# A change to a kernel

A Trainium2 kernel in raw Bass. Each change is traced through the code before it is run; then its result is given, and at the end why.

## The inputs

From the reference program:

~~~python
kernel_name = 'mk_prb_d2_jaxref_r4_11d51d'
~~~

The reference program's inputs, by name, type and shape:

~~~text
L0_attn_x: float32 [4, 1024, 256]
L0_attn_Wq: float32 [256, 256]
L0_attn_Wk: float32 [256, 256]
L0_attn_Wv: float32 [256, 256]
L0_attn_Wfc: float32 [256, 256]
L0_attn_bfc: float32 [256]
L0_attn_gamma: float32 [256]
L0_attn_beta: float32 [256]
L0_ffn_W1: float32 [256, 1024]
L0_ffn_b1: float32 [1024]
L0_ffn_W2: float32 [1024, 256]
L0_ffn_b2: float32 [256]
L1_attn_ln1_w: float32 [256]
L1_attn_ln1_b: float32 [256]
L1_attn_Wqk: float32 [64, 256]
L1_attn_bqk: float32 [64]
L1_attn_Wv: float32 [512, 256]
L1_attn_bv: float32 [512]
L1_attn_Wg: float32 [512, 256]
L1_attn_bg: float32 [512]
L1_attn_Wo: float32 [256, 512]
L1_attn_bo: float32 [256]
L1_attn_ln2_w: float32 [256]
L1_attn_ln2_b: float32 [256]
L1_attn_gamma: float32 [4, 64]
L1_attn_beta: float32 [4, 64]
L1_attn_pos_emb: float32 [65]
L1_ffn_Wg: float32 [8, 256]
L1_ffn_W1: float32 [8, 512, 256]
L1_ffn_b1: float32 [8, 512]
L1_ffn_A1: float32 [8, 16, 256]
L1_ffn_B1: float32 [8, 512, 16]
L1_ffn_W2: float32 [8, 256, 512]
L1_ffn_b2: float32 [8, 256]
L1_ffn_A2: float32 [8, 16, 512]
L1_ffn_B2: float32 [8, 256, 16]
L1_ffn_W3: float32 [8, 512, 256]
L1_ffn_b3: float32 [8, 512]
L1_ffn_A3: float32 [8, 16, 256]
L1_ffn_B3: float32 [8, 512, 16]
~~~

## The kernel

This version passes the check below. Parts that the changes do not touch are left out, as marked.

~~~python
import numpy as np
import concourse.bass as bass
from concourse import mybir
from contextlib import ExitStack
F32 = mybir.dt.float32
I32 = mybir.dt.int32
F32R = mybir.dt.float32r
ALU = mybir.AluOpType
ACT = mybir.ActivationFunctionType
AX = mybir.AxisListType
P = 128
BATCH, SEQ, DIM = 4, 1024, 256
# ... lines 13 to 15 left out
DC = DIM // P
INTER = 1024
IC = INTER // P
E, HID, R, TOPK = 8, 512, 16, 2
HC = HID // P
EXPERT = 3 * DC * HID
# ... lines 22 to 27 stand in the diff
SLOTS = SLOTS_T * P
EPS = 1e-5
# ... lines 30 to 32 left out
for _name, _length in (("L1_attn_bv", H1), ("L1_attn_bqk", QK), ("L1_attn_bo", DIM), ("L1_attn_ln2_w", DIM),
                       ("L1_attn_ln2_b", DIM), ("L1_attn_gamma", 4 * QK), ("L1_attn_beta", 4 * QK)):
# ... lines 35 to 46 stand in the diff
"""
def units_of_batch():
    return [(kind, int(n)) for kind, n in (u.split(":") for u in LAYER0_UNITS.split())]
def hold(engine, passed, semaphore, value):
    engine.wait_ge(semaphore, value)
    engine.sem_inc(passed, 1)
def t_uses(unit):
# ... lines 54 to 60 stand in the diff
        return n // 4 + 1
    return 1 if kind in ("XT", "PT", "VV", "LT", "EL") else 0
def normed_rows(order):
    out = []
    for at, (kind, n) in enumerate(order):
        if kind == "AV":
            out.append(("attn", n))
        elif kind in ("W2", "FC") and ("FC" if kind == "W2" else "W2", n) in order[:at]:
# ... lines 69 to 72 left out
def numbered(order, uses):
    at, out = 0, {}
# ... lines 75 to 78 left out
def build(nc, io, out):
    ctx = ExitStack()
    def sb(name, shape, dt=F32, at=ctx):
        return at.enter_context(nc.sbuf_tensor(name, shape, dt))
    def sem(name):
        return ctx.enter_context(nc.semaphore(name))
    with ctx:
        bank = [ctx.enter_context(nc.psum_tensor(f"bank{i}", [P, 512], F32)) for i in range(4, 8)]
        wide = [ctx.enter_context(nc.psum_tensor(f"wide{i}", [P, 1024], F32)) for i in range(2)]
# ... lines 88 to 90 left out
            "ident": sb("ident", [P, P]),
            "varn": sb("xn1_var", [P, TILES]),
        }
        scr = {
# ... lines 95 to 99 left out
            "experts": nc.dram_tensor("experts_scratch", [E, P, 2, EXPERT], F32).ap(),
# ... lines 101 to 104 left out
            "wv1": sb("wv1", [P, DC, H1]), "wg1": sb("wg1", [P, DC, H1]), "wqk1": sb("wqk1", [P, DC, QK]),
            "wo1": sb("wo1", [P, EC, DIM]), "rout": sb("router", [P, DC, E]),
            "cols1": sb("cols1", [P, 8]),
            "rows1": sb("rows1", [P, ROWS1_N]),
            "same": sb("same_group", [P, P]), "bias": sb("distance_bias", [P, P]),
# ... lines 110 to 120 left out
        with ExitStack() as held:
            keep["experts"] = sb("expert_ring", [P, 2, 2, EXPERT], F32R, held)
            keep["expert_bias"] = sb("expert_bias", [P, 2, BIASES], F32, held)
            keep["expert_in"] = [held.enter_context(nc.semaphore(f"expert_in{i}")) for i in range(2)]
# ... lines 125 to 128 left out
def layer0(nc, io, keep, scr, psum):
    ctx = ExitStack()
    def sb(name, shape, dt=F32):
        return ctx.enter_context(nc.sbuf_tensor(name, shape, dt))
    def sem(name):
        return ctx.enter_context(nc.semaphore(name))
# ... lines 135 to 139 left out
    T, G, S = psum["T"], psum["G"], psum["S"]
    ident = keep["ident"]
    with ctx:
# ... lines 143 to 157 left out
        hid = sb("hid", [P, 2, 512])
        xn1 = sb("xn1", [P, TPB, DIM])
# ... lines 160 to 171 stand in the diff
        mv = sb("mv", [P, TPB, 2])
        ve = sb("ve", [P, TPB])
# ... lines 174 to 187 left out
        rinv = sb("rinv", [P, 2])
        prob = xp
# ... lines 190 to 197 stand in the diff
        attn_w_in, ffn_w_in, const_in = sem("attn_weights_in"), sem("ffn_weights_in"), sem("consts_in")
        x_in, x1_stored, xn1_stored = sem("x_in"), sem("x1_stored"), sem("xn1_stored")
        matrix_in = [sem(f"matrix_in{i}") for i in range(2)]
# ... lines 201 to 207 stand in the diff
        t_done, g_done = [[sem(f"{n}_done{i}") for i in range(2)] for n in ("transposes", "product")]
        t_taken, g_taken = [[sem(f"{n}_taken{i}") for i in range(2)] for n in ("transposes", "product")]
# ... lines 210 to 229 left out
        def taken_t(b, u, k=0):
            i, n = t_use(b, u, k, 1)
            return t_taken[i], n
        def taken_g(b, u):
            i, n = g_use(b, u, 1)
            return g_taken[i], n
# ... lines 236 to 238 left out
        def x_half(b):
            return xb[:, bass.ds(b % 2, 1), :, :].rearrange("p o t d -> p (o t) d")
        def fold_part(n, part):
            return folds[:, part, (n % 2) * 512:(n % 2 + 1) * 512]
# ... lines 243 to 260 stand in the diff
                sp.wait_ge(matrix_ready, 12 * b + 2 * j + 2 + 2)
                sp.dma_start(scr["experts"][bass.ds(e, 1), :, :, 2 * HID * m:2 * HID * (m + 1)].rearrange("e p h n -> (e p) h n"),
                             folds[:].bitcast(F32)).then_inc(matrix_out, 16)
            def store(b):
                sp.wait_ge(var1_ready, TPB * b + TPB)
                sp.dma_start(x1_b[bass.ds(b, 1)].rearrange("o p t d -> p (o t) d"), x_half(b)).then_inc(x1_stored, 16)
                sp.wait_ge(xn1_ready, TPB * b + TPB)
# ... lines 268 to 275 stand in the diff
            sp.dma_start(rows[:, 0, :], io["L0_attn_bfc"].to_broadcast([P, DIM])).then_inc(const_in, 16)
            sp.dma_start(rows[:, 1, :], io["L0_ffn_b2"].to_broadcast([P, DIM])).then_inc(const_in, 16)
            sp.dma_start(mask[:], io["causal"]).then_inc(const_in, 16)
            sp.dma_start(w10, io["L0_ffn_W1"].rearrange("(c p) k -> p c k", p=P)).then_inc(ffn_w_in, 16)
# ... lines 280 to 287 stand in the diff
            def batch(b, last):
                if not last:
                    sp.wait_ge(var_ready, b + 1)
# ... lines 291 to 297 stand in the diff
                for j in range(6):
                    if not last or j < 4:
                        sp.wait_ge(*taken_g(b, ("EP", 2 * j + 1)))
# ... lines 301 to 309 left out
            sp.wait_ge(x1_stored, 16 * BATCH + 16)
            sp.wait_ge(xn1_stored, 16 * BATCH + 16)
# ... lines 312 to 340 stand in the diff
            pool.wait_ge(ffn_high, 2)
            tt(w2[:, 1, :, :], w20, w2[:, 0, :, :], ALU.subtract).then_inc(ffn_split, 1)
# ... lines 343 to 349 stand in the diff
                    pool.wait_ge(xn_ready, TPB * b + t + 1)
                    xs = xb[:, bass.ds(b % 2, 1), t, :].rearrange("p o d -> p (o d)")
                    tt(xs, xs, crow[:], ALU.add).then_inc(bias_added, 1)
                for kind, n in normed_rows(ORDER):
                    if kind == "attn":
                        pool.wait_ge(avar_ready, TPB * b + n + 1)
                        tt(rsa[:, n % 2:n % 2 + 1], vea[:, n % 2:n % 2 + 1], half[:, 0:1], ALU.pow).then_inc(arstd_ready, 1)
                        if n == 0 and last:
                            pool.wait_ge(x1_stored, 16 * BATCH)
                            nc.gpsimd.memset(xb[:, BATCH % 2, :, :], 0.0).then_inc(half_ready, 1)
                        if n == 5 and not last:
                            rstd(b + 1)
                        if n < 6:
                            for k in (2 * n, 2 * n + 1):
                                pool.wait_ge(*is_high(b, ("EL", k)))
                                tt(fold_part(k, 1), fold[:, k % 2, :], fold_part(k, 0), ALU.subtract).then_inc(matrix_ready, 1)
# ... lines 366 to 370 left out
            pool.sem_inc(matrix_ready, 2)
# ... lines 372 to 375 left out
        def _(pe):
            mm, tr = nc.tensor.matmul, nc.tensor.transpose
            def times(o, stationary, moving, first, last):
                for q, (i, j) in enumerate(((0, 0), (0, 1), (1, 0))):
# ... lines 380 to 391 stand in the diff
                              start=(kc == 0), stop=(kc == DC - 1))
            last.then_inc(pre_done, 1)
            pe.wait_ge(const_in, 96)
            pe.wait_ge(beta_spread, 1)
            for c in range(DC):
                last = mm(G[1][:, 0:DIM], beta_rows[:, c, :], wfc0[:, c, :], start=(c == 0), stop=(c == DC - 1))
            last.then_inc(pre_done, 1)
            pe.wait_ge(wqk_split, 1)
            with pe.Fori(0, BATCH) as b:
                def t_bank(u, k=0):
                    i, n = t_use(b, u, k, 0)
                    pe.wait_ge(t_taken[i], n)
                    return T[i], t_done[i]
                def g_bank(u):
                    i, n = g_use(b, u, 0)
                    pe.wait_ge(g_taken[i], n)
                    return G[i], g_done[i]
                for u in ORDER:
                    kind, n = u
                    if kind == "XT":
                        pe.wait_ge(xn_ready, TPB * b + 2 * n + 2)
                        o, done = t_bank(u)
# ... lines 414 to 416 left out
                        last.then_inc(done, 1)
                    elif kind == "PT":
                        c2, h = n // 2, n % 2
                        pe.wait_ge(*taken_t(b, ("XT", 2 * h + 1)))
                        o, done = g_bank(u)
# ... lines 422 to 425 left out
                    elif kind == "VV":
# ... lines 427 to 429 left out
                        o, done = g_bank(u)
# ... lines 431 to 448 left out
                    elif kind == "TP":
                        pe.wait_ge(probs_ready, TPB * b + n + 1 + 2)
                        for k in range(n // 4 + 1):
                            o, done = t_bank(u, k)
# ... lines 453 to 455 left out
                    elif kind == "AV":
# ... lines 457 to 460 left out
                        o, done = g_bank(u)
                        for m in range(n + 1):
                            last = times(o[:, 0:DIM], lambda i: prT[:, i, m, :], lambda i: v[:, i, m, :], m == 0, m == n)
                        last.then_inc(done, 1)
                    elif kind == "LT":
                        pe.wait_ge(ln_ready, TPB * b + n + 1)
                        o, done = t_bank(u)
                        for c in range(DC):
                            last = tr(o[:, c * P:(c + 1) * P], res[:, c * P:(c + 1) * P], ident[:])
                        last.then_inc(done, 1)
                    elif kind == "FC":
                        pe.wait_ge(*taken_t(b, ("LT", n)))
                        o, done = g_bank(u)
# ... lines 474 to 476 left out
                        last.then_inc(done, 1)
                    elif kind == "W1":
# ... lines 479 to 481 left out
                        o, done = g_bank(u)
# ... lines 483 to 485 left out
                        last.then_inc(done, 1)
                    elif kind == "W2":
                        h, t = n // 4, n % 4
                        pe.wait_ge(hid_low, 2 * IC * b + IC * (h + 1) + 2)
                        o, done = g_bank(u)
                        for c in range(IC):
# ... lines 492 to 533 stand in the diff
            copy(w1[:, 0, :, :], w10).then_inc(ffn_high, 1)
            copy(w2[:, 0, :, :], w20).then_inc(ffn_high, 1)
            act.sem_inc(probs_ready, 2)
            for i in range(2):
                act.sem_inc(t_taken[i], 1)
                act.sem_inc(g_taken[i], 1)
            act.wait_ge(const_in, 96)
            with act.Fori(0, BATCH) as b:
                def bank(u, k=0, g=False):
                    i, n = g_use(b, u, 0) if g else t_use(b, u, k, 0)
                    act.wait_ge((g_done if g else t_done)[i], n)
                    return (G if g else T)[i]
# ... lines 546 to 550 left out
                for u in ORDER:
                    kind, n = u
                    if kind == "XT":
                        copy(xnT[:, 0, :, 2 * n * P:(2 * n + 2) * P],
                             bank(u)[:].rearrange("p (c t) -> p c t", c=DC)).then_inc(high_ready, 1)
                    elif kind == "PT":
                        copy(pT[:, 0, n // 2, (n % 2) * 512:(n % 2 + 1) * 512], bank(u, g=True)[:]).then_inc(high_ready, 1)
                    elif kind == "VV":
                        copy(v[:, 0, 2 * n:2 * n + 2, :].rearrange("p t d -> p (t d)"), bank(u, g=True)[:]).then_inc(high_ready, 1)
# ... lines 560 to 563 left out
                    elif kind == "TP":
                        for k in range(n // 4 + 1):
                            m0, m1 = 4 * k, min(n + 1, 4 * k + 4)
                            copy(prT[:, 0, m0:m1, :].rearrange("p m q -> p (m q)"),
                                 bank(u, k)[:, 0:(m1 - m0) * P]).then_inc(high_ready, 1)
                    elif kind == "LT":
                        copy(lnT[:, 0, :], bank(u)[:, 0:DIM]).then_inc(high_ready, 1)
                    elif kind == "W1":
                        o, bias = bank(u, g=True), cols[:, 4 + n % IC:5 + n % IC]
# ... lines 573 to 584 stand in the diff
                            act.wait_ge(matrix_out, 16 * (6 * b + n // 2 + 1))
                        copy(fold_part(n, 0), fold[:, n % 2, :]).then_inc(high_ready, 1)
        @block.vector
        def _(dve):
            tt, ts = nc.vector.tensor_tensor, nc.vector.tensor_scalar
            steps = [0]
            def own(ins, b=None):
                steps[0] += 1
                ins.then_inc(v_step, 1)
                hold(dve, v_held, v_step, steps[0] if b is None else VPRE - 2 + VN * b + steps[0])
# ... lines 595 to 598 left out
            def variances(b, last):
# ... lines 600 to 603 left out
                ts(ve[:], mv[:, :, 1], EPS, None, ALU.add).then_inc(var_ready, 1)
            def normalise(nb, tiles):
                dve.wait_ge(rstd_ready, nb + 1)
                for t in tiles:
                    ts(xn[:, t, :], xb[:, bass.ds(nb % 2, 1), t, :].rearrange("p o d -> p (o d)"), mv[:, t, 0:1],
                       rs[:, t:t + 1], ALU.subtract, ALU.mult).then_inc(xn_ready, 1)
# ... lines 610 to 613 left out
            dve.wait_ge(attn_w_in, 48)
# ... lines 615 to 641 left out
            def batch(b, first_batch, last_batch):
# ... lines 643 to 645 left out
                def low(parts, o, u, k=0, g=False):
# ... lines 647 to 656 left out
                for u in ORDER:
# ... lines 658 to 677 left out
                    elif kind == "AV":
# ... lines 679 to 681 left out
                        nc.vector.scalar_tensor_tensor(out=res[:], in0=o[:, 0:DIM], scalar=rinv[:, i:i + 1],
                                                       in1=v[:, 0, n, :], op0=ALU.mult, op1=ALU.add).then_inc(taken_g(b, u)[0], 1)
# ... lines 684 to 687 left out
                        ts(vea[:, i:i + 1], mva[:, i, 1:2], EPS, None, ALU.add).then_inc(avar_ready, 1)
                        dve.wait_ge(arstd_ready, TPB * b + n + 1)
                        ts(res[:], res[:], mva[:, i, 0:1], rsa[:, i:i + 1], ALU.subtract, ALU.mult).then_inc(ln_ready, 1)
# ... lines 691 to 699 left out
                    elif kind in ("W2", "FC"):
# ... lines 701 to 703 left out
                        if second:
                            dve.wait_ge(*taken_g(b, other))
                        else:
                            dve.wait_ge(bias_added, TPB * b + n + 1)
                        tt(x_tile(n), x_tile(n), o[:, 0:DIM], ALU.add).then_inc(taken_g(b, u)[0], 1)
                        if second:
                            hold(dve, v_held, *taken_g(b, u))
                            x1_whole(n)
                    elif kind == "W1":
                        dve.wait_ge(*taken_g(b, u))
# ... lines 714 to 721 stand in the diff
                    if not last_batch and u == ("W2", 4):
                        normalise(b + 1, range(4, TPB))
                    if u == ("W2", 5):
                        for t in range(4):
                            normalise1(b, t)
                    if u == ("W2", 6):
                        normalise1(b, 4)
                    if u == ("W2", 7):
# ... lines 730 to 736 left out
            dve.sem_inc(hid_low, 2)
# ... lines 738 to 741 left out
def route(nc, io, keep, scr, psum):
    ctx = ExitStack()
    def sb(name, shape, dt=F32):
        return ctx.enter_context(nc.sbuf_tensor(name, shape, dt))
    def sem(name):
        return ctx.enter_context(nc.semaphore(name))
    T, S = psum["T"], psum["S"]
    CNT = psum["G"][0]
    ident = keep["ident"]
# ... lines 751 to 758 stand in the diff
        xt = sb("xt", [P, 2, TPB, DIM])
        xT = sb("xT", [P, 2, 2, DC, P])
# ... lines 761 to 763 left out
        before, ones, iota8, iotaT = (sb("before", [P, P]), sb("ones", [P, P]), sb("iota8", [P, E]),
                                      sb("iotaT", [P, SLOTS_T]))
        first, second, both = (sb(n, [P, TILES, E]) for n in ("chosen1", "chosen2", "chosen"))
# ... lines 767 to 777 left out
        last_rank = sb("last_rank", [P, 1])
        slotf = sb("slotf", [P, TOPK, TILES])
# ... lines 780 to 787 stand in the diff
                                                    sem("gates_ready"))
        v_step, varn_ready, r2_ready = sem("route_step"), sem("xn1_var_ready"), sem("r2_ready")
        half = sb("half2", [P, TILES])
        scaled, bias_ready = sem("band_scaled"), sem("distance_bias_ready")
        block = ctx.enter_context(nc.Block())
# ... lines 793 to 804 stand in the diff
                sp.dma_start(row[:, a[0]:a[0] + a[1]], io[name].to_broadcast([P, a[1]])).then_inc(r_in, 16)
            for n, t in (("before", before), ("ones", ones), ("iota8", iota8), ("iotaT", iotaT)):
# ... lines 807 to 810 left out
            sp.dma_start(posb[:], io["L1_attn_pos_emb"].to_broadcast([P, 2 * MAXREL + 1])).then_inc(c_in, 16)
# ... lines 812 to 818 left out
        def _(pool):
# ... lines 820 to 828 left out
            while terms > 1:
                pool.wait_ge(scaled, MAXREL + k)
                terms, k = terms // 2, k + 1
                tt(band[:, 1:terms + 1, :], band[:, 1:terms + 1, :], band[:, terms + 1:2 * terms + 1, :], ALU.add).then_inc(scaled, 1)
            pool.wait_ge(scaled, MAXREL + k)
            tt(keep["bias"][:], band[:, 0, :], band[:, 1, :], ALU.add).then_inc(bias_ready, 1)
        def logit_bank(n):
            return S[n // 2 % 2][:, n % 2 * 512:n % 2 * 512 + 2 * E]
        def logits_of(pe, n):
# ... lines 838 to 840 left out
            for t in range(2):
                for c in range(DC):
                    last = nc.tensor.matmul(logit_bank(n)[:, t * E:(t + 1) * E], xT[:, n % 2, t, c, :],
                                            rout[:, c, :], start=(c == 0), stop=(c == DC - 1))
            last.then_inc(l_done, 1)
        @block.tensor
# ... lines 847 to 874 stand in the diff
            for c in range(DC):
                mm(S[0][:, 512:512 + QK], spread[:, c, :], wqk1[:, c, :], start=(c == 0), stop=(c == DC - 1))
            for e in range(EC):
                for c in range(DC):
                    last = mm(S[1][:, e:e + 1], wg1[:, c, e * P:(e + 1) * P], cols[:, 2 + c:3 + c],
                              start=(c == 0), stop=(c == DC - 1))
            last.then_inc(rowprod, 1)
            pe.wait_ge(folded, 1)
# ... lines 883 to 899 left out
            mm(CNT[:, 0:TILES * E], before[:], bo, start=True, stop=True)
            mm(CNT[:, TILES * E:2 * TILES * E], ones[:], bo, start=True, stop=True).then_inc(counted, 1)
        @block.scalar
# ... lines 903 to 922 stand in the diff
                    act.wait_ge(l_done, n - 1)
                copy(xT[:, n % 2, :, :, :].rearrange("p t c q -> p (t c q)"), T[n % 2][:]).then_inc(t_taken, 1)
# ... lines 925 to 929 left out
        def _(dve):
            steps = [0]
            tt, ts = nc.vector.tensor_tensor, nc.vector.tensor_scalar
            def own(ins):
                steps[0] += 1
                ins.then_inc(v_step, 1)
                dve.wait_ge(v_step, steps[0])
            ts(keep["varn"][:], keep["varn"][:], EPS, None, ALU.add).then_inc(varn_ready, 1)
# ... lines 938 to 940 left out
            last.then_inc(spread_ready, 1)
            dve.wait_ge(rowprod, 1)
# ... lines 943 to 945 left out
            tt(cols[:, 4:8], cols[:, 4:8], S[1][:, 0:EC], ALU.add).then_inc(folded, 1)
# ... lines 947 to 1037 left out
class Products:
# ... lines 1039 to 1041 left out
        self.n, self.banks, self.done, self.sems = len(self.order), banks, done, taken
        self.at = {u: i for i, u in enumerate(self.order)}
        self.who = {u: taker[u[0]] for u in self.order}
        self.count = {e: sum(w == e for w in self.who.values()) for e in taken}
    def bank(self, u):
        return self.at[u] % self.banks
# ... lines 1048 to 1060 left out
def attention(nc, io, keep, scr, psum, b0, out):
# ... lines 1062 to 1064 left out
    def sb(name, shape, dt=F32):
        return ctx.enter_context(nc.sbuf_tensor(name + tag, shape, dt))
    def sem(name):
        return ctx.enter_context(nc.semaphore(name + tag))
# ... lines 1069 to 1071 left out
    T = psum["T"]
    banks = [psum["G"][0][:], psum["G"][1][:]] + [w[:, k:k + 512] for w in psum["S"] for k in (0, 512)]
    ident, wv1, wg1, wqk1, wo1 = (keep[n] for n in ("ident", "wv1", "wg1", "wqk1", "wo1"))
    cols, rows, rope = keep["cols1"], keep["rows1"], keep["rope"]
    def row(name):
        at, n = ROWS1[name]
        return rows[:, at:at + n]
    with ctx:
# ... lines 1080 to 1108 left out
        v_step, v_held, half_ready = sem("vector_step"), keep["held"]["vector"], sem("half_ready")
# ... lines 1110 to 1198 left out
        def _(pe):
            mm, tr = nc.tensor.matmul, nc.tensor.transpose
            with pe.Fori(0, NB) as b:
                def t_bank(un):
                    n = T_AT[un]
                    hold(pe, pe_held, t_taken, T_N * b + n + 1)
                    return T[n % 2]
                def taken_t(un):
                    return t_taken, T_N * b + T_AT[un] + 1 + 2
                for un in ORDER:
# ... lines 1209 to 1243 left out
                    elif kind == "AT":
# ... lines 1245 to 1247 left out
                        for t in range(4):
                            at = slice((4 * n + t) * P, (4 * n + t + 1) * P)
# ... lines 1250 to 1272 left out
        def _(act):
            def copy(o, i, scale=1.0):
                return nc.scalar.activation(o, i, ACT.Copy, scale=scale)
# ... lines 1276 to 1315 left out
        def _(dve):
            steps = [0]
            tt, ts, stt = nc.vector.tensor_tensor, nc.vector.tensor_scalar, nc.vector.scalar_tensor_tensor
            V_N = VB[last_half]
            def own(ins):
                steps[0] += 1
                ins.then_inc(v_step, 1)
                hold(dve, v_held, v_step, V_N * b + steps[0])
# ... lines 1324 to 1415 left out
def load_expert(pool, io, keep, scr, j):
    arrived = keep["expert_in"][j % 2]
# ... lines 1418 to 1422 left out
def moe(nc, io, keep, scr, psum):
    ctx = ExitStack()
    def sb(name, shape, dt=F32):
        return ctx.enter_context(nc.sbuf_tensor(name, shape, dt))
    def sem(name):
        return ctx.enter_context(nc.semaphore(name))
    B = psum["T"] + psum["G"]
    W = [w[:, k:k + 512] for w in psum["S"] for k in (0, 512)]
    T = B[0:2]
    YB = [B[2][:, 0:DIM], B[3][:, 0:DIM]]
    H = [(W[0], W[1]), (W[2], W[3])]
    ident, experts, table = keep["ident"], keep["experts"], keep["tile_rank"]
# ... lines 1435 to 1438 left out
    with ctx:
# ... lines 1440 to 1496 left out
        def _(pe):
            mm, tr = nc.tensor.matmul, nc.tensor.transpose
# ... lines 1499 to 1504 left out
            def times(o, parts, e, at, n, first, last):
                for q, (i, w) in enumerate(((0, 0), (0, 1), (1, 0))):
                    moving = experts[:, bass.ds(e % 2, 1), w, at:at + n].rearrange("p o n -> p (o n)")
                    ins = mm(o, parts[i], moving, start=(first and q == 0), stop=(last and q == 2))
# ... lines 1509 to 1524 left out
            def step(s, r, k, last):
# ... lines 1526 to 1533 left out
                for c in range(HC):
                    ins = tr(T[1][:, c * P:(c + 1) * P], g[:, k % 2, c * P:(c + 1) * P], ident[:])
# ... lines 1536 to 1541 left out
                for c in range(HC):
                    ins = times(YB[k % 2], [gT[:, k % 2, i, c, :] for i in range(2)], e, 2 * DC * HID + c * DIM, DIM,
# ... lines 1544 to 1547 left out
        def _(act):
            def copy(o, i):
                return nc.scalar.activation(o, i, ACT.Copy)
# ... lines 1551 to 1568 left out
        def _(dve):
# ... lines 1570 to 1572 left out
            def low(parts, bank, high, taken, s):
# ... lines 1574 to 1598 left out
            def step(s, r, k, last):
# ... lines 1600 to 1609 left out
                tt(y[:, k % RING, :], YB[k % 2], bias(e, 2 * HID, DIM), ALU.add).then_inc(y_taken, 1)
            every_tile(dve, step)
def constants():
    i = np.arange(P)
    distance = np.minimum(np.abs(i[:, None] - i[None, :]), MAXREL)
    same = i[:, None] // GROUP == i[None, :] // GROUP
# ... lines 1616 to 1621 left out
    return {
        "ident": np.eye(P, dtype=f),
        "causal": np.where(i[None, :] <= i[:, None], 0.0, MASKED).astype(f),
        "before": (i[:, None] < i[None, :]).astype(f),
        "ones": np.ones((P, P), f),
        "iota8": np.broadcast_to(np.arange(E, dtype=f), (P, E)),
        "iotaT": np.broadcast_to(np.arange(SLOTS_T, dtype=f), (P, SLOTS_T)),
        "band": ((distance[:, None, :] == np.arange(MAXREL + 1)[None, :, None]) & same[:, None, :]).astype(f),
# ... lines 1630 to 1635 stand in the diff
    "L1_attn_ln1_w", "L1_attn_ln1_b", "L1_attn_Wqk", "L1_attn_bqk", "L1_attn_Wv", "L1_attn_bv",
    "L1_attn_Wg", "L1_attn_bg", "L1_attn_Wo", "L1_attn_bo", "L1_attn_ln2_w", "L1_attn_ln2_b",
    "L1_attn_gamma", "L1_attn_beta", "L1_attn_pos_emb", "L1_ffn_Wg", "L1_ffn_W1", "L1_ffn_b1",
    "L1_ffn_A1", "L1_ffn_B1", "L1_ffn_W2", "L1_ffn_b2", "L1_ffn_A2", "L1_ffn_B2", "L1_ffn_W3",
    "L1_ffn_b3", "L1_ffn_A3", "L1_ffn_B3",
]
def kernel(**inputs):
# ... lines 1643 to 1645 left out
    arrays, io = {}, {}
    data = {n: np.asarray(inputs[n]) for n in _INS}
# ... lines 1648 to 1653 stand in the diff
        a = np.ascontiguousarray(a)
        arrays[f"in_{n}"] = a
        io[n] = nc.dram_tensor(f"in_{n}", a.shape, mybir.dt.from_np(a.dtype), kind="ExternalInput").ap()
# ... lines 1657 to 1660 left out
~~~

## The check

Each version is built for the chip and then run in the instruction-level simulator with its race detector on. The run must end, and the outputs must be finite and agree with the reference within bounds. A version can fail by a data race, a semaphore race, a deadlock, NaN or inf, wrong values, a read of memory that it has not written, or a refusal by the build. The simulator fills memory that was never written with NaN and refuses most reads of bytes that still belong to an earlier tile. The race detector takes semaphore waits and drains, with what follows from them, as order. Queue order serves between TensorE's matmuls and transposes, except in the row-tile case below; on another engine it does not order a compute instruction's write after an earlier compute instruction's read, whatever the distance. It also counts as data races, when nothing orders them, two engines on one PSUM bank and 32-partition quadrant, reads included; two matmuls from different row tiles of one tiling mode into one bank and quadrant; and two Pool instructions in which different Q7 cores both read or both write the same 16 partitions, the cores being counted from each operand's start partition. A wait on an engine's compute instruction covers its earlier compute instructions. Most reads of SBUF or PSUM bytes last written under another tensor's name are refused, padding included.

## Change 1, to the kernel above

~~~diff
--- before.py
+++ after.py
@@ -22,6 +22,7 @@
 BIASES = 2 * HID + DIM
 PIECE = 32
 STACK = 3 * PIECE
+LORA = HID + DIM
 QK, H1, GROUP, MAXREL = 64, 512, 64, 32
 EC = H1 // P
 SLOTS_T = TOKENS * TOPK // P + E
@@ -35,12 +36,12 @@
     ROWS1[_name] = (ROWS1_N, _length)
     ROWS1_N += _length
 LAYER0_UNITS = """
-    XT:0 XT:1 VV:0 XT:2 VV:1 XT:3 VV:2 PT:0 PT:2 VV:3 PT:1 PT:3 S:0 S:1 ET:0
+    XT:0 XT:1 VV:0 XT:2 VV:1 XT:3 VV:2 PT:0 PT:2 VV:3 PT:1 PT:3 S:0 S:1
     TP:0 W1:0 W1:1 S:2 W1:2 W1:3 EP:0 EP:1 AV:0
-    TP:1 ET:1 W1:4 W1:5 EL:0 EL:1 S:3 W1:6 W1:7 LT:0 EP:2 EP:3 AV:1 EL:2 FC:0 ET:2
-    TP:2 W2:0 EL:3 W2:1 EP:4 LT:1 EP:5 AV:2 S:4 EL:4 FC:1 ET:3
-    TP:3 W2:2 S:5 LT:2 EL:5 EP:6 W2:3 FC:2 EP:7 AV:3 ET:4 EL:6 W1:8
-    TP:4 EL:7 S:6 W1:9 LT:3 EP:8 EP:9 AV:4 ET:5 FC:3 W1:10
+    TP:1 W1:4 W1:5 EL:0 EL:1 S:3 W1:6 W1:7 LT:0 EP:2 EP:3 AV:1 EL:2 FC:0
+    TP:2 W2:0 EL:3 W2:1 EP:4 LT:1 EP:5 AV:2 S:4 EL:4 FC:1
+    TP:3 W2:2 S:5 LT:2 EL:5 EP:6 W2:3 FC:2 EP:7 AV:3 EL:6 W1:8
+    TP:4 EL:7 S:6 W1:9 LT:3 EP:8 EP:9 AV:4 FC:3 W1:10
     TP:5 EL:8 EL:9 S:7 W1:11 LT:4 EP:10 AV:5
     TP:6 EL:10 W1:12 W1:13 FC:4 EP:11 LT:5 AV:6 EL:11 W1:14 FC:5
     TP:7 W1:15 LT:6 AV:7 FC:6 W2:4 W2:5 LT:7 W2:6 W2:7 FC:7
@@ -54,7 +55,7 @@
     kind, n = unit
     if kind == "TP":
         return n // 4 + 1
-    return 1 if kind in ("XT", "LT", "ET", "EP") else 0
+    return 1 if kind in ("XT", "LT") else 0
 def high_parts(unit):
     kind, n = unit
     if kind == "TP":
@@ -160,12 +161,8 @@
         res = sb("res", [P, DIM])
         lnT = sb("lnT", [P, 2, DIM], F32R)
         raw = sb("raw", [P, 2, 2 * HID])
-        rawA = sb("rawA", [P, 2, HID])
-        rawB = sb("rawB", [P, 2, HC, R])
-        highB = sb("highB", [P, HC, R], F32R)
-        partsB = sb("partsB", [P, 2, HC, STACK])
-        partsA = sb("partsA", [P, 2, HID], F32R)
-        partsBT = sb("partsBT", [P, HID], F32R)
+        lora = sb("lora", [P, 2, LORA])
+        loras = sb("lora_parts", [P, 2, LORA], F32R)
         fold = sb("fold", [P, 2, 512])
         folds = sb("folded_matrix", [P, 2, 2 * HID], F32R)
         st = sb("st", [P, TPB, 6])
@@ -190,8 +187,7 @@
         xn = xp[:].rearrange("p a (t d) -> p (a t) d", d=DIM)
         w10 = xb[:, 1, :, :].rearrange("p t d -> p (t d)").rearrange("p (c n) -> p c n", c=DC)
         w20 = xn1[:]
-        wq0, wk0, wv0, wfc0 = (raw[:, k // 2, k % 2 * HID:(k % 2 + 1) * HID].rearrange("p (c n) -> p c n", c=DC)
-                               for k in range(4))
+        wv0, wfc0 = (raw[:, 1, k * HID:(k + 1) * HID].rearrange("p (c n) -> p c n", c=DC) for k in range(2))
         wqT, wkT = (fold[:, k, :].rearrange("p (c n) -> p c n", c=DC) for k in range(2))
         beta_rows = hid[:, 0, 0:DC * P].rearrange("p (c n) -> p c n", c=DC)
         rows = hid[:, 1, :].rearrange("p (c n) -> p c n", c=2)
@@ -201,7 +197,6 @@
         matrix_out, matrix_ready = sem("matrix_out"), sem("matrix_parts_ready")
         factors_ready = sem("factors_ready")
         p_step, p_held, v_held = sem("gpsimd_step"), keep["held"]["gpsimd"], keep["held"]["vector"]
-        wT_done, wT_copied = sem("wqk_transposed"), sem("wqk_transposes_copied")
         pre_done, wqk_high, wqk_split = sem("pre_products_done"), sem("wqk_high"), sem("wqk_split")
         attn_split, ffn_high, ffn_split = sem("attn_weights_split"), sem("ffn_weights_high"), sem("ffn_weights_split")
         beta_spread, half_ready, zeroed = sem("beta_spread"), sem("half_ready"), sem("slots_zeroed")
@@ -243,18 +238,11 @@
         @block.sync
         def _(sp):
             def load_matrix(b, j):
-                e, m = 2 * b + j // 3, j % 3
-                name = ("1", "3", "2")[m]
-                k = DC if m == 2 else HC
+                m = 6 * b + j
                 arrived = matrix_in[j % 2]
-                sp.dma_start(raw[:, j % 2, :].rearrange("p (c n) -> p c n", c=k),
-                             io["L1_ffn_W" + name][bass.ds(e, 1)].rearrange("e (c p) n -> p (e c) n", p=P)
+                sp.dma_start(raw[:, j % 2, :], io["expert_weights"][bass.ds(m, 1)].rearrange("o p n -> (o p) n")
                              ).then_inc(arrived, 16)
-                for part in range(3):
-                    sp.dma_start(rawA[PIECE * part:PIECE * part + R, j % 2, 0:DIM if m < 2 else HID],
-                                 io["L1_ffn_A" + name][bass.ds(e, 1)].rearrange("e r n -> (e r) n")).then_inc(arrived, 16)
-                sp.dma_start(rawB[:, j % 2, 0:k, :],
-                             io["L1_ffn_B" + name][bass.ds(e, 1)].rearrange("e (c p) r -> p (e c) r", p=P)
+                sp.dma_start(lora[0:STACK, j % 2, :], io["expert_lora"][bass.ds(m, 1)].rearrange("o p n -> (o p) n")
                              ).then_inc(arrived, 16)
             def store_matrix(b, j):
                 e, m = 2 * b + j // 3, j % 3
@@ -268,8 +256,8 @@
                 sp.dma_start(xn1_b[bass.ds(b, 1)].rearrange("o p t d -> p (o t) d"), xn1[:]).then_inc(xn1_stored, 16)
             sp.dma_start(xb[:, 0, :, :], x_b[0]).then_inc(x_in, 16)
             sp.dma_start(ident[:], io["ident"]).then_inc(attn_w_in, 16)
-            sp.dma_start(wq0, io["L0_attn_Wq"].rearrange("(c p) k -> p c k", p=P)).then_inc(attn_w_in, 16)
-            sp.dma_start(wk0, io["L0_attn_Wk"].rearrange("(c p) k -> p c k", p=P)).then_inc(attn_w_in, 16)
+            sp.dma_start(wqT, io["L0_attn_Wq"].rearrange("(c p) d -> p c d", p=P)).then_inc(attn_w_in, 16)
+            sp.dma_start(wkT, io["L0_attn_Wk"].rearrange("(c p) d -> p c d", p=P)).then_inc(attn_w_in, 16)
             sp.dma_start(wv0, io["L0_attn_Wv"].rearrange("(c p) k -> p c k", p=P)).then_inc(const_in, 16)
             sp.dma_start(wfc0, io["L0_attn_Wfc"].rearrange("(c p) k -> p c k", p=P)).then_inc(const_in, 16)
             sp.dma_start(cols[:], io["cols0"]).then_inc(const_in, 16)
@@ -280,8 +268,6 @@
             sp.dma_start(w20, io["L0_ffn_W2"].rearrange("(c p) k -> p c k", p=P)).then_inc(ffn_w_in, 16)
             for start_full in (x1_stored, xn1_stored, matrix_out):
                 sp.sem_inc(start_full, 16)
-            sp.wait_ge(half_ready, 3)
-            sp.wait_ge(wT_done, 2)
             load_matrix(0, 0)
             sp.wait_ge(attn_split, 3)
             load_matrix(0, 1)
@@ -291,7 +277,7 @@
                     sp.wait_ge(x1_stored, 16 * b + 16)
                     sp.dma_start(x_half(b + 1), x_b[bass.ds(b + 1, 1)].rearrange("o p t d -> p (o t) d")).then_inc(x_in, 16)
                 else:
-                    sp.wait_ge(half_ready, 4)
+                    sp.wait_ge(half_ready, 2)
                     sp.dma_start(scr["xs"].rearrange("(p s) d -> p (s d)", p=P).rearrange("p (k n) -> p k n", n=TPB * DIM),
                                  xb[:, BATCH % 2, :, :].rearrange("p t d -> p (t d)").unsqueeze(1).to_broadcast(
                                      [P, SLOTS_T // TPB, TPB * DIM])).then_inc(zeroed, 16)
@@ -312,29 +298,19 @@
         @block.gpsimd
         def _(pool):
             tt = nc.gpsimd.tensor_tensor
-            steps = [0]
             def factors(b, j):
-                def own(ins):
-                    steps[0] += 1
-                    ins.then_inc(p_step, 1)
-                    hold(pool, p_held, p_step, 18 * b + steps[0])
-                i, k, w = j % 2, DC if j % 3 == 2 else HC, HID if j % 3 == 2 else DIM
-                hold(pool, p_held, matrix_in[i], 80 * (3 * b + j // 2 + 1))
-                nc.gpsimd.tensor_copy(partsA[:, i, 0:w], rawA[:, i, 0:w])
-                own(nc.gpsimd.tensor_copy(highB[:, 0:k, :], rawB[:, i, 0:k, :]))
-                pieces = partsB[:, i, 0:k, :].rearrange("p c (s w) -> p c s w", w=PIECE)
-                nc.gpsimd.tensor_copy(pieces[:, :, 0:2, 0:R], highB[:, 0:k, :].unsqueeze(2).to_broadcast([P, k, 2, R]))
-                own(tt(pieces[:, :, 2, 0:R], rawB[:, i, 0:k, :], highB[:, 0:k, :], ALU.subtract))
-                low = slice(PIECE, 2 * PIECE)
-                own(tt(partsA[low, i, 0:w], rawA[low, i, 0:w], partsA[low, i, 0:w], ALU.subtract))
-                pool.sem_inc(factors_ready, 1)
+                i, w = j % 2, HID if j % 3 == 2 else DIM
+                high, low = slice(PIECE, 2 * PIECE), slice(2 * PIECE, STACK)
+                hold(pool, p_held, matrix_in[i], 32 * (3 * b + j // 2 + 1))
+                nc.gpsimd.tensor_copy(loras[0:STACK, i, :], lora[0:STACK, i, :]).then_inc(p_step, 1)
+                hold(pool, p_held, p_step, 6 * b + j + 1)
+                tt(loras[high, i, 0:w], lora[high, i, 0:w], loras[high, i, 0:w], ALU.subtract).then_inc(factors_ready, 1)
+                tt(loras[low, i, w:], lora[low, i, w:], loras[low, i, w:], ALU.subtract).then_inc(factors_ready, 1)
             def rstd(b):
                 pool.wait_ge(var_ready, b + 1)
                 tt(rs[:], ve[:], half[:], ALU.pow).then_inc(rstd_ready, 1)
             nc.gpsimd.memset(half[:], -0.5).then_inc(half_ready, 1)
-            nc.gpsimd.memset(rawA[:], 0.0).then_inc(half_ready, 1)
-            nc.gpsimd.memset(partsB[:], 0.0).then_inc(half_ready, 1)
-            pool.wait_ge(half_ready, 3)
+            pool.wait_ge(half_ready, 1)
             rstd(0)
             pool.wait_ge(ffn_high, 1)
             tt(w1[:, 1, :, :], w10, w1[:, 0, :, :], ALU.subtract).then_inc(ffn_split, 1)
@@ -343,7 +319,6 @@
             pool.wait_ge(ffn_split, 2)
             pool.wait_ge(attn_split, 3)
             def batch(b, last):
-                steps[0] = 0
                 factors(b, 0)
                 factors(b, 1)
                 for t in range(TPB):
@@ -380,12 +355,6 @@
                     ins = mm(o, stationary(i), moving(j), start=(first and q == 0), stop=(last and q == 2))
                 return ins
             pe.wait_ge(attn_w_in, 48)
-            for n, w in enumerate((wq0, wk0)):
-                for kc in range(DC):
-                    for c in range(DC):
-                        last = tr(S[n][:, (kc * DC + c) * P:(kc * DC + c + 1) * P], w[:, c, kc * P:(kc + 1) * P], ident[:])
-                last.then_inc(wT_done, 1)
-            pe.wait_ge(wT_copied, 2)
             for c in range(DC):
                 for kc in range(DC):
                     last = mm(G[0][:, c * DIM:(c + 1) * DIM], wqT[:, kc, c * P:(c + 1) * P], wkT[:, kc, :],
@@ -492,42 +461,23 @@
                             last = times(o[:, 0:DIM], lambda i: hT[:, i, c, t * P:(t + 1) * P], lambda i: w2[:, i, c, :],
                                          c == 0, c == IC - 1)
                         last.then_inc(done, 1)
-                    elif kind == "ET":
-                        pe.wait_ge(factors_ready, 6 * b + n + 1)
-                        o, done = t_bank(u)
-                        for c in range(DC if n % 3 == 2 else HC):
-                            last = tr(o[0:STACK, c * P:(c + 1) * P], partsB[:, n % 2, c, :], ident[:])
-                        last.then_inc(done, 1)
                     elif kind == "EP":
                         j, c = n // 2, n % 2
-                        A, BT = partsA[0:STACK, j % 2, :], partsBT[0:STACK, :]
-                        o, done = t_bank(u)
+                        pe.wait_ge(factors_ready, 12 * b + 2 * j + 2)
+                        o, done = g_bank(u)
                         if j % 3 < 2:
-                            for h in range(HC):
-                                last = tr(o[:, h * P:(h + 1) * P],
-                                          raw[:, j % 2, h * DIM + c * P:h * DIM + (c + 1) * P], ident[:])
+                            last = mm(o[:], loras[0:STACK, j % 2, c * P:(c + 1) * P], loras[0:STACK, j % 2, DIM:],
+                                      start=True, stop=True)
                         else:
                             for h in range(2):
-                                for d in range(DC):
-                                    last = tr(o[:, (DC * h + d) * P:(DC * h + d + 1) * P],
-                                              raw[:, j % 2, d * HID + (2 * c + h) * P:d * HID + (2 * c + h + 1) * P], ident[:])
-                        last.then_inc(done, 1)
-                        pe.wait_ge(*taken_t(b, ("ET", j)))
-                        o, done = g_bank(u)
-                        if j % 3 < 2:
-                            last = mm(o[:], A[:, c * P:(c + 1) * P], BT, start=True, stop=True)
-                        else:
-                            for h in range(2):
-                                last = mm(o[:, h * DIM:(h + 1) * DIM], A[:, (2 * c + h) * P:(2 * c + h + 1) * P],
-                                          BT[:, 0:DIM], start=True, stop=True)
+                                last = mm(o[:, h * DIM:(h + 1) * DIM],
+                                          loras[0:STACK, j % 2, (2 * c + h) * P:(2 * c + h + 1) * P],
+                                          loras[0:STACK, j % 2, HID:], start=True, stop=True)
                         last.then_inc(done, 1)
         @block.scalar
         def _(act):
             def copy(o, i):
                 return nc.scalar.activation(o, i, ACT.Copy)
-            for n, w in enumerate((wqT, wkT)):
-                act.wait_ge(wT_done, n + 1)
-                copy(w, S[n][:, 0:512].rearrange("p (k d) -> p k d", k=DC)).then_inc(wT_copied, 1)
             act.wait_ge(pre_done, 1)
             copy(wqk[:, 0, :, :].rearrange("p c d -> p (c d)"), G[0][:]).then_inc(wqk_high, 1)
             act.wait_ge(ffn_w_in, 32)
@@ -573,12 +523,6 @@
                         act.wait_ge(hid_low, 2 * IC * b + n + 1)
                         nc.scalar.activation(hT[:, 0, n % IC, :], o[:], ACT.Relu, bias=bias)
                         nc.scalar.activation(hid[:, n % 2, :], o[:], ACT.Relu, bias=bias).then_inc(taken_g(b, u)[0], 1)
-                    elif kind == "ET":
-                        w = DIM if n % 3 == 2 else HID
-                        copy(partsBT[0:STACK, 0:w], bank(u)[0:STACK, 0:w]).then_inc(taken_t(b, u)[0], 1)
-                    elif kind == "EP":
-                        act.wait_ge(matrix_ready, 12 * b + n + 1)
-                        copy(fold[:, n % 2, :], bank(u)[:]).then_inc(taken_t(b, u)[0], 1)
                     elif kind == "EL":
                         act.wait_ge(*taken_g(b, ("EP", n)))
                         if n % 2 == 0:
@@ -714,8 +658,9 @@
                         tt(hT[:, 1, n % IC, :], hid[:, n % 2, :], hT[:, 0, n % IC, :], ALU.subtract).then_inc(hid_low, 1)
                     elif kind == "EP":
                         o = g_full(u)
-                        dve.wait_ge(*taken_t(b, u))
-                        tt(fold[:, n % 2, :], fold[:, n % 2, :], o[:], ALU.add).then_inc(taken_g(b, u)[0], 1)
+                        dve.wait_ge(matrix_ready, 12 * b + n + 1)
+                        tt(fold[:, n % 2, :], raw[:, n // 2 % 2, n % 2 * 512:(n % 2 + 1) * 512], o[:],
+                           ALU.add).then_inc(taken_g(b, u)[0], 1)
                     if not last_batch and u == ("FC", 6):
                         hold(dve, v_held, *taken_t(b, ("TP", 7), 1))
                         normalise(b + 1, range(0, 4))
@@ -751,8 +696,6 @@
     wv1, wg1, wqk1, wo1, rout = keep["wv1"], keep["wg1"], keep["wqk1"], keep["wo1"], keep["rout"]
     cols, row = keep["cols1"], keep["rows1"]
     with ctx:
-        raw = sb("raw1", [P, 3, EC, DIM])
-        rawqk = sb("rawqk", [QK + E, DIM])
         posb = sb("posb", [P, 2 * MAXREL + 1])
         band = sb("band", [P, MAXREL + 1, P])
         spread = sb("spread", [P, DC, P])
@@ -780,8 +723,7 @@
         tilef = sb("tilef", [P, SLOTS_T])
         w_in, r_in, c_in = sem("l1_weights_in"), sem("rows_in"), sem("route_consts_in")
         x_in = [sem(f"xn1_in{i}") for i in range(2)]
-        wt_done, wt_taken, spread_ready, rowprod, folded = (sem("l1_transposed"), sem("l1_transposes_taken"),
-            sem("ln1_bias_spread"), sem("l1_bias_products"), sem("l1_folded"))
+        spread_ready, rowprod, folded = sem("ln1_bias_spread"), sem("l1_bias_products"), sem("l1_folded")
         t_done, t_taken, l_done, l_taken = (sem("xn1_transposed"), sem("xn1_transposes_taken"), sem("logits_done"),
                                             sem("logits_taken"))
         chosen, counted, diff_ready, gates_ready = (sem("experts_chosen"), sem("choices_counted"), sem("diff_ready"),
@@ -793,12 +735,9 @@
         xn1_b = scr["xn1"].rearrange("(b t p) d -> b p t d", p=P, t=TPB)
         @block.sync
         def _(sp):
-            sp.dma_start(rawqk[0:QK, :], io["L1_attn_Wqk"]).then_inc(w_in, 16)
-            sp.dma_start(rawqk[QK:QK + E, :], io["L1_ffn_Wg"]).then_inc(w_in, 16)
-            sp.dma_start(raw[:, 0, :, :], io["L1_attn_Wv"].rearrange("(c p) n -> p c n", p=P)).then_inc(w_in, 16)
-            sp.dma_start(raw[:, 1, :, :], io["L1_attn_Wg"].rearrange("(c p) n -> p c n", p=P)).then_inc(w_in, 16)
-            sp.dma_start(raw[:, 2, :, :].rearrange("p e d -> p (e d)").rearrange("p (c n) -> p c n", c=DC),
-                         io["L1_attn_Wo"].rearrange("(c p) n -> p c n", p=P)).then_inc(w_in, 16)
+            for w, name in ((rout, "L1_ffn_Wg"), (wv1, "L1_attn_Wv"), (wqk1, "L1_attn_Wqk"), (wg1, "L1_attn_Wg"),
+                            (wo1, "L1_attn_Wo")):
+                sp.dma_start(w[:], io[name].rearrange("(c p) n -> p c n", p=P)).then_inc(w_in, 16)
             sp.dma_start(cols[:], io["cols1"]).then_inc(r_in, 16)
             sp.dma_start(xt[:, 0, :, :], xn1_b[0]).then_inc(x_in[0], 16)
             for name, a in ROWS1.items():
@@ -847,28 +786,6 @@
         def _(pe):
             mm, tr = nc.tensor.matmul, nc.tensor.transpose
             pe.wait_ge(w_in, 80)
-            for c in range(DC):
-                last = tr(T[0][:, c * (QK + E):(c + 1) * (QK + E)], rawqk[:, c * P:(c + 1) * P], ident[0:QK + E, 0:QK + E])
-            last.then_inc(wt_done, 1)
-            n = 1
-            for w in range(2):
-                for c in range(DC):
-                    if n >= 2:
-                        pe.wait_ge(wt_taken, n - 1)
-                    for e in range(EC):
-                        last = tr(T[n % 2][:, e * P:(e + 1) * P], raw[:, w, e, c * P:(c + 1) * P], ident[:])
-                    last.then_inc(wt_done, 1)
-                    n += 1
-            wo_raw = raw[:, 2, :, :].rearrange("p e d -> p (e d)")
-            for e2 in range(2):
-                pe.wait_ge(wt_taken, n - 1)
-                for e in range(2):
-                    for c in range(DC):
-                        last = tr(T[n % 2][:, (DC * e + c) * P:(DC * e + c + 1) * P],
-                                  wo_raw[:, c * H1 + (2 * e2 + e) * P:c * H1 + (2 * e2 + e + 1) * P], ident[:])
-                last.then_inc(wt_done, 1)
-                n += 1
-            pe.wait_ge(wt_taken, n)
             pe.wait_ge(spread_ready, 1)
             for c in range(DC):
                 mm(S[0][:, 0:H1], spread[:, c, :], wv1[:, c, :], start=(c == 0), stop=(c == DC - 1))
@@ -903,20 +820,6 @@
         def _(act):
             def copy(o, i):
                 return nc.scalar.activation(o, i, ACT.Copy)
-            act.wait_ge(wt_done, 1)
-            t0 = T[0][:, 0:DC * (QK + E)].rearrange("p (c n) -> p c n", c=DC)
-            copy(wqk1[:], t0[:, :, 0:QK])
-            copy(rout[:], t0[:, :, QK:QK + E]).then_inc(wt_taken, 1)
-            n = 1
-            for w in (wv1, wg1):
-                for c in range(DC):
-                    act.wait_ge(wt_done, n + 1)
-                    copy(w[:, c, :], T[n % 2][:]).then_inc(wt_taken, 1)
-                    n += 1
-            for e2 in range(2):
-                act.wait_ge(wt_done, n + 1)
-                copy(wo1[:, 2 * e2:2 * e2 + 2, :].rearrange("p e d -> p (e d)"), T[n % 2][:]).then_inc(wt_taken, 1)
-                n += 1
             for n in range(4 * BATCH):
                 act.wait_ge(t_done, n + 1)
                 if n >= 2:
@@ -1630,6 +1533,20 @@
         "same_group": same.astype(f),
         "rope": rope.reshape(2, TPB, P, QK).transpose(2, 0, 1, 3).astype(f),
     }
+_EXPERT_INS = ["L1_ffn_W1", "L1_ffn_W3", "L1_ffn_W2", "L1_ffn_A1", "L1_ffn_A3", "L1_ffn_A2", "L1_ffn_B1", "L1_ffn_B3",
+               "L1_ffn_B2"]
+def expert_layouts(data):
+    weights = np.zeros((E, 3, P, 2 * HID), np.float32)
+    lora = np.zeros((E, 3, STACK, LORA), np.float32)
+    for m, name in enumerate(("1", "3", "2")):
+        w, a, b = (data["L1_ffn_" + k + name] for k in "WAB")
+        k, wide = (DC, DIM) if m < 2 else (HC, HID)
+        weights[:, m] = w.transpose(0, 2, 1).reshape(E, k, P, -1).transpose(0, 2, 1, 3).reshape(E, P, 2 * HID)
+        for part in range(3):
+            at = slice(PIECE * part, PIECE * part + R)
+            lora[:, m, at, 0:wide] = a
+            lora[:, m, at, wide:] = b.transpose(0, 2, 1)
+    return weights.reshape(3 * E, P, 2 * HID), lora.reshape(3 * E, STACK, LORA)
 _INS = [
     "L0_attn_x", "L0_attn_Wq", "L0_attn_Wk", "L0_attn_Wv", "L0_attn_Wfc", "L0_attn_bfc",
     "L0_attn_gamma", "L0_attn_beta", "L0_ffn_W1", "L0_ffn_b1", "L0_ffn_W2", "L0_ffn_b2",
@@ -1648,6 +1565,11 @@
     laid = {"cols0": np.concatenate([data[n].reshape(-1, P) for n in ("L0_attn_gamma", "L0_attn_beta", "L0_ffn_b1")]).T,
             "cols1": np.concatenate([data[n].reshape(-1, P) for n in ("L1_attn_ln1_w", "L1_attn_ln1_b", "L1_attn_bg")]).T,
             "expert_bias": np.concatenate([data[n] for n in ("L1_ffn_b1", "L1_ffn_b3", "L1_ffn_b2")], 1)}
+    laid["expert_weights"], laid["expert_lora"] = expert_layouts(data)
+    for n in ("L0_attn_Wq", "L0_attn_Wk", "L1_attn_Wv", "L1_attn_Wg", "L1_attn_Wqk", "L1_attn_Wo", "L1_ffn_Wg"):
+        data[n] = data[n].T
+    for n in _EXPERT_INS:
+        del data[n]
     for n in ("L0_attn_bfc", "L0_ffn_b2", "L1_attn_pos_emb", *ROWS1):
         data[n] = data[n].reshape(1, -1)
     for n, a in {**data, **laid, **constants()}.items():
~~~

### Trace

1. The hunks, in order.
- `LORA = HID + DIM` = 768.
- The `ET` units leave the order; `t_uses` drops `ET` and `EP`, so there are fewer T bank uses.
- `rawA`, `rawB`, `highB`, `partsB`, `partsA`, `partsBT` give way to `lora` (F32) and `loras` (F32R), each [P, 2, 768].
- `wq0`, `wk0` go; `wv0`, `wfc0` stay in `raw[:, 1]`; `wT_done`, `wT_copied` go.
- `load_matrix`: two DMAs, into `raw[:, j % 2]` and `lora[0:STACK, j % 2]`, on `matrix_in`.
- Wq, Wk are loaded straight into `wqT`, `wkT` (both in `fold`).
- SP loses the waits `half_ready, 3` and `wT_done, 2`; the last wait becomes `half_ready, 2`.
- `factors`: one copy, two subtractions, counts on `matrix_in`, `p_step`, `factors_ready`.
- Two memsets go; `steps[0] = 0` goes.
- PE loses the prologue transposes and `ET`; `EP` waits on `factors_ready` and uses only a G bank.
- ACT loses the prologue copies, `ET` and `EP`.
- DVE `EP` waits on `matrix_ready`, reads `raw` and the G bank, writes `fold`.
- `route`: `raw1`, `rawqk` and three transpose stages go; five weights are loaded directly on `w_in`.
- Host: `expert_layouts`, transposed weights, deleted inputs.

2. Semaphore counts. `matrix_in[i]` gains 2 × 16 = 32 per load, three loads per slot and batch. The wait `32 * (3 * b + j // 2 + 1)` is 32 for (0,0), 64 for (0,2), 128 for (1,0), 384 for (3,5). `p_step` gains one per call; `6 * b + j + 1` runs 1 to 24. `half_ready` gains one from the `half` memset and one from the `xb` memset, so SP's wait of 2 needs both. `attn_w_in` stays at 48 (three DMAs) and `w_in` at 80 (five). The totals agree.

3. First loads. `load_matrix(0, 0)` now waits for nothing. Does anything still occupy its targets? `raw[:, 0]` held `wq0` and `wk0`, which no longer exist, and `lora` has no earlier writer. `raw[:, 1]` holds `wv0`, `wfc0`, and `sp.wait_ge(attn_split, 3)` still precedes `load_matrix(0, 1)`.

4. Written bytes and values. The DMA fills `lora[0:96, i, 0:768]` whole, with host zeros in rows 16 to 31 of each piece, so the removed memsets are not missed. The copy fills the same range of `loras`, and the matmuls read partitions 0 to 95 only. Piece 0 holds A high and B high, piece 1 A low and B high, piece 2 A high and B low: three product terms. For j % 3 < 2, w = 256, the stationary is `c * P:(c + 1) * P` and the moving `DIM:` is 512 wide, one bank. For j % 3 == 2, w = 512 and `HID:` is 256 wide. `weights[e, m, p]` holds k chunks of the transposed matrix: for W1, chunk c is columns 512c to 512c + 511; for W2, four chunks of 256, two per unit, matching `o[:, h * DIM:(h + 1) * DIM]`. Index `6 * b + j` equals 3e + m.

5. `fold` in the prologue. The DMAs write `wqT`, `wkT`; PE reads after `attn_w_in, 48`. DVE's first write to `fold` follows `g_full(("EP", 0))`, a wait on a later PE instruction, which covers those matmuls.

6. DVE `EP`. For n = 0, 1 the wait is 1, 2, met by the initial 2 (`pool.sem_inc(matrix_ready, 2)`); for n = 2 it is 3, Pool's subtraction for k = 0, which itself follows `is_high(b, ("EL", 0))`. Both readers of `fold[:, 0]` are thus done. Has `raw` landed when DVE reads it? The chain is `matrix_in` 32, Pool's hold, `factors_ready`, PE, `g_done`, DVE. Reloading `raw` waits on `taken_g(b, ("EP", 2 * j + 1))`, incremented by that DVE read. `raw` is in SBUF and `o` in PSUM, so one PSUM input only.

7. Overwriting `loras[:, i]` at j + 2. The copy waits on `matrix_in`, whose load waited on `taken_g` of `EP 2j+1`, which follows the matmul and both subtractions of j. That ordering holds; the loads that cross the batch are left out.

8. Pool neighbours: the two subtractions. No wait stands between them. The first touches partitions 32 to 63, columns `0:w`; the second partitions 64 to 95, columns `w:`. Counting cores from each operand's start partition, cores 0 and 1 serve 32–47 and 48–63 in the first, 64–79 and 80–95 in the second. No 16 partitions are shared, so the Q7 rule does not fire here.

9. Pool neighbours: copy against subtraction. The copy starts at partition 0, so core 2 reads `lora[32:48]` and writes `loras[32:48]`; the first subtraction uses core 0 for the same partitions. `hold(pool, p_held, p_step, 6 * b + j + 1)` stands between them, and it also covers the second subtraction.

10. Subtraction of one call against the copy of the next. `batch` calls `factors(b, 0)` then `factors(b, 1)` with nothing between. The subtractions of (0,0) end with `.then_inc(factors_ready, 1)`, and Pool never waits on `factors_ready`. The next copy is preceded only by `hold(pool, p_held, matrix_in[1], 32)`. That load was issued after `attn_split, 3`, which does not follow from the subtractions. In the old code the last `tt` was wrapped in `own(...)`, so Pool waited for its completion before the next call; that wait is removed.

11. Do the two conflict? The bytes differ (slot 0 against slot 1), but the partitions do not. The subtraction on `high` reads and writes partitions 32–47 with core 0; the copy of slot 1 reads and writes partitions 32–47 with core 2. On `low` it is core 0 against core 4 for partitions 64–79. The check counts different cores both reading or both writing the same 16 partitions as a race, and names no condition on bytes. The Trainium skill, GPSIMD Engine Reference, states that consecutive Pool instructions are no barrier between cores. The pair is unordered on the first batch, on every schedule. The same holds for the subtractions of (0,1) against `tt(xs, xs, crow[:], ALU.add)` over all 128 partitions, preceded only by `xn_ready`.

12. `factors_ready`. PE waits for `12 * b + 2 * j + 2`, always even: 2, 4, up to 48. Later increments come after later instructions on the same queue, and the value 2 needs both subtractions of (0,0).

13. `route`. The router `rout` was formerly covered by `wt_taken`; PE's `wait_ge(w_in, 80)` now precedes all its reads. Lines on other engines that touch `wv1`, `wg1`, `wqk1` are left out; `rowprod` follows `w_in` through PE.

14. Weighing. Counts, layouts, space and DMA ordering close. The open fault is in steps 10 and 11: Pool instructions with start partitions 32 and 64 left unordered against a following Pool instruction starting at partition 0, first met between `factors(0, 0)` and `factors(0, 1)`. The doubt is whether the detector also demands overlapping bytes. The forecast is a data race.

Verdict before the run: it fails with a data race (chance of passing: 33 in 100).

### Result

The version failed with a data race.

~~~text
RaceCondition: Serialization hazard (Pool instruction with Q7 core 0 reading SBUF partitions 32-47 then Pool instruction with Q7 core 2 reading SBUF partitions 32-47): the earlier instruction is Pool instruction #11 and engine Pool is only synchronized with Pool instructions through #10 when the current instruction issues; two Q7 cores both reading, or both writing, the same 16 SBUF partitions at the same time can corrupt data and hang the Pool engine (seen on trn2 hardware). Make the Pool engine wait for the earlier instruction's completion before it issues the current one.
Earlier instruction:
I-336 :  PL TensorTensor out=[dt.float32r@lora_parts_set+49152:[[1536, 32], [1, 256]]] in=[dt.float32@lora_set+49152:[[1536, 32], [1, 256]], dt.float32r@lora_parts_set+49152:[[1536, 32], [1, 256]]] op=AluOpType.subtract  update:S[factors_ready]++1
Current instruction:
I-340 :  PL TensorCopy out=[dt.float32r@lora_parts_set+768:[[1536, 96], [1, 768]]] in=[dt.float32@lora_set+768:[[1536, 96], [1, 768]]]  update:S[gpsimd_step]++1
~~~

## Trying a fix

Steps 10 and 11 found it. I-336, instruction #11, is `factors(0, 0)`'s subtraction on `high`: core 0, partitions 32-47. I-340 is `factors(0, 1)`'s copy, core 2 there; Pool is synchronized only through #10. Pool must await both `factors_ready` increments after every call, which also covers the `xs` additions.

~~~diff
--- before.py
+++ after.py
@@ -307,4 +307,5 @@
                 tt(loras[high, i, 0:w], lora[high, i, 0:w], loras[high, i, 0:w], ALU.subtract).then_inc(factors_ready, 1)
                 tt(loras[low, i, w:], lora[low, i, w:], loras[low, i, w:], ALU.subtract).then_inc(factors_ready, 1)
+                hold(pool, p_held, factors_ready, 12 * b + 2 * j + 2)
             def rstd(b):
                 pool.wait_ge(var_ready, b + 1)
~~~

Each call adds two increments, so the hold is met by its own call's second subtraction and cannot deadlock. Both subtractions then finish before any later Pool instruction, and `p_step` already orders the copy before them. The same wait serves every batch. Remaining risks are a fault in the new layouts or in loads crossing a batch, hidden until now, and a left-out count on `p_held`, which is unlikely since the change already altered its increments. Chance of passing: 80 in 100.

The patched version passed the check.

The run confirms that this wait, placed inside `factors`, clears the reported fault and that nothing hidden behind it fails the check; the patched version was not run on a chip. It cures the fault: Pool waits for both subtractions to complete, and PE's wait is unchanged. It gives up the overlap of the subtractions with the next Pool instruction. The risk named for `p_held` was a guess at left-out lines, and the run did not bear it out.

## Why change 1 failed

The deciding rule comes from the check: two Pool instructions in which different Q7 cores both read or both write the same 16 partitions need a completion wait or an explicit drain between them, whatever the bytes. The original kernel had such a subtraction too, `tt(partsA[low, i, 0:w], ...)`, and `own(...)` around it made Pool wait for its completion. The message says that the pattern can corrupt data and hang Pool on trn2.

The trace in hindsight. The forecast was right. Steps 10 and 11 decided it, and they hold.

The result settles step 14's doubt: overlapping bytes are not required, since the slots differ. The further pairs of step 11 (`low` against the copy, the subtractions against `tt(xs, xs, crow[:], ALU.add)`) were not reported; the patched version orders them through the hold on `factors_ready` at the end of each call.

Left-out lines carried step 5 (`g_full`), step 6 (`is_high`, the reload after `taken_g`), step 7 and step 13. Step 12's conclusion holds: the subtractions of (0,1) issue only after Pool's hold on `p_step` for the copy of (0,1), and by the check a wait on an engine's compute instruction covers its earlier compute instructions, here both subtractions of (0,0).

To carry over. When a change removes a wait on Pool's queue, or moves or adds a Pool instruction, check each Pool instruction against the later ones that may issue before it completes. If different cores, counted from each operand's start partition, both read or both write the same 16 partitions, the later one must be held until the earlier has completed, even on disjoint bytes. Pool may wait on the earlier instruction's semaphore, or on another that follows from its completion.
